# A change to a kernel

A Trainium2 kernel in raw Bass. Each change is traced through the code before it is run; then its result is given, and at the end why.

## The inputs

The reference program's inputs, by name, type and shape:

~~~text
L0_attn_hidden_states: float32 [16, 256, 128]
L0_attn_Wq: float32 [128, 128]
L0_attn_bq: float32 [128]
L0_attn_Wk: float32 [128, 128]
L0_attn_bk: float32 [128]
L0_attn_Wv: float32 [128, 128]
L0_attn_bv: float32 [128]
L0_ffn_norm1_w: float32 [128]
L0_ffn_norm2_w: float32 [128]
L0_ffn_Wq: float32 [128, 128]
L0_ffn_Wdkv: float32 [64, 128]
L0_ffn_Wuk: float32 [128, 64]
L0_ffn_Wuv: float32 [128, 64]
L0_ffn_Wo: float32 [128, 128]
L0_ffn_ln_g: float32 [64]
L0_ffn_ln_b: float32 [64]
L0_ffn_gate_w: float32 [4, 128]
L0_ffn_gate_b: float32 [4]
L0_ffn_W1: float32 [4, 512, 128]
L0_ffn_b1: float32 [4, 512]
L0_ffn_W2: float32 [4, 128, 512]
L0_ffn_b2: float32 [4, 128]
~~~

## The kernel

This version passes the check below. Parts that the changes do not touch are left out, as marked.

~~~python
import numpy as np
import concourse.bass as bass
from concourse import mybir
from contextlib import ExitStack
B, S, D = 16, 256, 128
P = 128
T = S // P
H, HD = 16, 8
L = 64
E, F = 4, 512
FC = F // P
PARTS = 3
STACK = PARTS * PARTS * HD
ROWS = STACK + PARTS
# ... lines 15 to 25 stand in the diff
        def sb(name, shape, dt=f32):
            return ctx.enter_context(nc.sbuf_tensor(name, shape, dt))
        def two(name, shape, dt=f32):
            return [sb(f"{name}{i}", shape, dt) for i in range(2)]
        def sem(name):
            return ctx.enter_context(nc.semaphore(name))
        def spread(ap, n):
            return ap.unsqueeze(len(ap.shape)).broadcast_to(tuple(ap.shape) + (n,))
        def past(v):
            return max(v, 0) if isinstance(v, int) else v
        ident = sb("ident", [P, P])
        ident16 = sb("ident16", [P, P], bf16)
        mask16 = sb("mask16", [P, 2, P], bf16)
        pool4 = sb("pool4", [P, T, P])
        rope = sb("rope", [P, 2, 2, T, 64])
        wa = sb("wa", [P, 3 * D])
        wb = sb("wb", [P, D + L])
# ... lines 43 to 45 left out
        n1w = sb("n1w", [P, 1])
        n2w = sb("n2w", [P, 1])
# ... lines 48 to 56 stand in the diff
        mhalf = sb("mhalf", [P, T])
        eps5 = sb("eps5", [P, T])
# ... lines 59 to 66 left out
        qkv = two("qkv", [P, T, 3 * D])
# ... lines 68 to 89 left out
        prob = two("prob", [P, HG, S + P])
        early = [t_[:, :, :].rearrange("p h q -> p (h q)") for t_ in prob]
# ... lines 92 to 97 stand in the diff
        oT = two("oT", [P, S])
        x1 = two("x1", [P, T, D])
# ... lines 100 to 106 stand in the diff
        sqk = two("sqk", [P, 2, T, 2])
# ... lines 108 to 110 left out
        klC = two("klC", [P, 2 * D])
# ... lines 112 to 131 stand in the diff
        m1 = ctx.enter_context(nc.psum_tensor("m1", [P, 512], f32))
# ... lines 133 to 139 stand in the diff
        bias_ready = sem("bias_ready")
# ... lines 141 to 183 left out
        o_ready = sem("o_ready")
# ... lines 185 to 191 left out
        z_ready = sem("z_ready")
        acc_ready = sem("acc_ready")
        zT_filled = sem("zT_filled")
        zT_ready = sem("zT_ready")
# ... lines 196 to 212 left out
        setup = sem("setup")
# ... lines 214 to 229 stand in the diff
            for b in (0, 1):
                step(b, b % 2)
            with eng.Fori(1, B // 2 - 1, 1) as i:
                for k in (0, 1):
                    b = 2 * i + k
                    step(b, k)
# ... lines 236 to 246 stand in the diff
                sp.wait_ge(l0_ready, past(2 * (b - 1)))
                sp.dma_start(x_in[p][:, :, :], dram["x"][bass.ds(b, 1)].rearrange("o (t p) d -> p (o t) d", p=P)
# ... lines 249 to 274 left out
            def step(b, p):
                if there(b, 2):
                    load_x(b + 2, p)
                if there(b, 1):
                    spread_qk(b + 1, 1 - p)
                spread_m(b, p, 0)
                spread_m(b, p, 1)
            def last():
                sp.wait_ge(pv_filled, 2 * B - 2)
# ... lines 284 to 295 stand in the diff
                return pool.tensor_tensor(o_, a, c, op)
            def layer_norm(b, p):
                n = 6 * b
                pool.wait_ge(mv_ready, 2 * b + 2)
                tt(ln[p][:, 0], mv[p][:, :, 1], eps5[:, :], ALU.add).then_inc(ln_ready, 1)
# ... lines 301 to 335 left out
            def rope_q(b, p):
                pool.wait_ge(projB_ready, b + 1)
                pool.wait_ge(qkT_filled, past(b - 1))
                tt(qs[p][:, :, :], qy[p][:, :, 0:D], spread(ln[p][:, 5], D), ALU.mult).then_inc(qrope_ready, 1)
                pool.wait_ge(qrope_ready, 3 * b + 1)
                rotate(qs[p], qrot[p], 0, qrope_ready, 3 * b + 2, p)
# ... lines 342 to 347 stand in the diff
                pool.wait_ge(qk_saved, past(SAVES * (b - 1)))
                tt(part[p][:, 1, :], res[p][:, :], zero[:, 0:1].broadcast_to((P, 2 * S)), ALU.add).then_inc(part2_ready, 1)
                pool.wait_ge(part2_ready, b + 1)
                pool.wait_ge(exp_filled, past(12 * (b - 1)))
# ... lines 352 to 356 left out
            def soft_k(b, p):
                pool.wait_ge(sqk_ready, 2 * b + 2)
                tt(kh[p][:, :, :], eqk[p][:, :, D:2 * D], spread(sqk[p][:, 1, :, 1], D), ALU.mult).then_inc(kh_ready, 1)
                pool.wait_ge(kh_ready, b + 1)
                tt(k3[p][:, :, :], kh[p][:, :, :], qkv[p][:, :, 2 * D:3 * D], ALU.mult).then_inc(k3_ready, 1)
# ... lines 362 to 367 stand in the diff
                pool.wait_ge(x1mv_ready, 2 * b + 2)
                tt(x1ln[p][:, 0], x1mv[p][:, :, 0], x1mv[p][:, :, 0], ALU.mult).then_inc(x1ln_ready, 1)
                pool.wait_ge(x1ln_ready, n + 1)
                tt(x1ln[p][:, 1], x1ln[p][:, 0], x1mv[p][:, :, 1], ALU.add).then_inc(x1ln_ready, 1)
                pool.wait_ge(x1ln_ready, n + 2)
                tt(x1ln[p][:, 2], x1ln[p][:, 1], eps6[:, :], ALU.add).then_inc(x1ln_ready, 1)
# ... lines 374 to 382 stand in the diff
                    layer_norm(b + 2, p)
                if there(b, 1):
                    parts(b + 1, q)
                    soft_k(b + 1, q)
                if there(b, -1):
                    finish(b - 1, q)
                if there(b, 2):
                    latent_scale(b + 2, p)
                    rope_q(b + 2, p)
# ... lines 392 to 409 stand in the diff
                        ones_at = bass.AP(tensor=a.tensor, offset=a.offset + HD,
                                          ap=[list(a.ap[0]), [H * P, T], [P + VW, HG], [1, 1]])
                        pool.memset(ones_at, 1.0).then_inc(setup, 1)
                pool.wait_ge(w_loaded, 16 * NW)
# ... lines 414 to 424 left out
                soft_shift(1, 1)
# ... lines 426 to 432 stand in the diff
                return act.activation(dst, src, ACT.Copy, scale=scale)
            def k_copy(b, p):
                act.wait_ge(k_filled, b + 1)
                act.wait_ge(krope_ready, past(2 * (b - 1)))
# ... lines 437 to 450 left out
            def evac(b, filled, ready, dst, src, n=1, k=0, scale=1.0):
                act.wait_ge(filled, n * b + k + 1)
                copy(dst, src, scale).then_inc(ready, 1)
# ... lines 454 to 470 left out
            def step(b, p):
# ... lines 472 to 495 left out
                if there(b, 1):
                    evac(b + 1, klC_filled, klC_ready, klC[q][:, :], m1[:, 0:2 * D])
                exp_chunk(b, p, 0, 3)
# ... lines 499 to 505 stand in the diff
                    evac(b + 1, mid_filled, mid_ready, mid[q][:, :], m1[:, 0:D])
# ... lines 507 to 522 left out
            def prologue():
# ... lines 524 to 535 left out
                evac(0, mid_filled, mid_ready, mid[0][:, :], m1[:, 0:D])
# ... lines 537 to 560 stand in the diff
                dve.wait_ge(src_ready, past(v))
# ... lines 562 to 588 left out
            def max_chunk(b, g, c, also=None, v=0):
                if also is not None:
                    dve.wait_ge(also, past(v))
                dve.wait_ge(max_filled, 12 * b + 6 * g + c + 1)
                if c == 0:
                    dve.wait_ge(msplit_ready, past(4 * (2 * b + g - 1)))
                if c < 2:
                    dst, src = nmax[g][:, 4 * c:4 * c + 4, 0], ps_max[c % 2][:, :].rearrange("p (h k) -> p h k", h=4)
                else:
                    dst, src = nmax[g][:, 2 * c - 4:2 * c - 2, 1], ps_max[c % 2][:, :].rearrange("p (h k) -> p h k", h=2)
                dve.tensor_reduce(dst, src, axis=AX.X, op=ALU.max, negate=True).then_inc(max_read, 1)
# ... lines 600 to 611 left out
            def pv_norm(b, p, g):
# ... lines 613 to 616 left out
                dve.tensor_tensor(o[p][:, :, g * HG:(g + 1) * HG, :], v[:, :, :, 0:HD], spread(rden[g][:, :, :], HD),
                                  ALU.mult).then_inc(o_ready, 1)
# ... lines 619 to 625 stand in the diff
            def residue1(b, p):
                dve.wait_ge(part1_ready, b + 1)
                dve.tensor_tensor(res[p][:, :], m0[:, :], part[p][:, 0, :], ALU.subtract).then_inc(res1_ready, 1)
# ... lines 629 to 638 stand in the diff
                if there(b, 2):
                    stats(x_in[p], bn[p], bn_ready, x_loaded, 16 * (b + 3))
                    max_chunk(b, 0, 1, bn_ready, 2 * (b + 3))
                    aggregate(bn[p], mv[p], mv_ready)
                else:
# ... lines 644 to 651 stand in the diff
                max_chunk(b, 1, 0)
                max_chunk(b, 1, 1)
                max_chunk(b, 1, 2)
                if there(b, 1):
                    soft_sum(b + 1, q)
                if there(b, -1):
                    pv_norm(b - 1, q, 1)
                max_chunk(b, 1, 3)
                max_chunk(b, 1, 4)
                if there(b, -1):
                    residual(b - 1, q)
                    max_chunk(b, 1, 5, x1bn_ready, 2 * b)
                    aggregate(x1bn[q], x1mv[q], x1mv_ready)
                else:
                    max_chunk(b, 1, 5)
                split_max(b, 1)
                if there(b, 2):
                    stats(qy[p][:, :, D:D + L], ybn[p], ybn_ready, projB_ready, b + 3)
# ... lines 670 to 675 stand in the diff
# ... lines 676 to 685 left out
            def prologue():
                dve.wait_ge(w_loaded, 16 * NW)
                for t_ in lat:
                    dve.memset(t_[:, :, L:P], 1.0)
# ... lines 690 to 695 stand in the diff
                chain = [0]
                def link(ins):
                    chain[0] += 1
                    ins.then_inc(bias_ready_v, 1)
# ... lines 700 to 717 left out
# ... lines 718 to 765 stand in the diff
                return pe.matmul(o_, lhsT, rhs, start=start, stop=stop)
            def xnT_(b, p):
                pe.wait_ge(xn_ready, 2 * b + 2)
                pe.wait_ge(res1_ready, b)
                for t in range(T):
                    ins = pe.transpose(m0[:, t * P:(t + 1) * P], xn[p][:, t, :], ident[:, :])
# ... lines 772 to 800 left out
            def max_chunk(b, p, g, c):
                n = 12 * b + 6 * g + c
                if c == 0:
                    pe.wait_ge(q_spread, PARTS * 16 * (b + 1))
                    pe.wait_ge(k_spread, PARTS * 16 * (b + 1))
                pe.wait_ge(max_read, past(n - 1))
                bank = ps_max[c % 2]
                t, nh, h0 = (0, 4, 4 * c) if c < 2 else (1, 2, 2 * c - 4)
                w = 512 // nh
                v = bank[:, :].rearrange("p (h k) -> p h k", h=nh)
                for i in range(nh):
                    col = (g * HG + h0 + i) * S
                    mm(bank[:, i * w:(i + 1) * w], qst[p][0:STACK, col + t * P:col + (t + 1) * P],
                             kst[p][0:STACK, col:col + w], start=(i == 0), stop=False)
                mm(v[:, :, t * P:(t + 1) * P], ident16[:, :], mask16[:, 0:1, :].broadcast_to((P, nh, P)),
                   start=False).then_inc(max_filled, 1)
# ... lines 817 to 831 left out
            def pv(b, p, g, heads):
# ... lines 833 to 836 left out
                for h in heads:
                    mm(ps_pv[:, 0:S], vals[p][:, 0, g * HG + h, :], prob[g][:, h, 0:S], start=(h == 0), stop=False)
                    ins = mm(ps_pv[:, P:S], vals[p][:, 1, g * HG + h, :], prob[g][:, h, S:S + P], start=False,
# ... lines 840 to 842 left out
            def v_(b, p):
                pe.wait_ge(l0_ready, 2 * b)
                pe.wait_ge(latT_ready, b + 1)
                for t in range(T):
                    ins = mm(m1[:, t * D:(t + 1) * D], latT[p][:, t * P:(t + 1) * P], wkv[:, D:2 * D])
# ... lines 848 to 855 stand in the diff
                    ins = pe.transpose(m2[:, t * P:(t + 1) * P], pvs[g][:, t * P:(t + 1) * P], ident[:, :])
                ins.then_inc(pvT_filled, 1)
            def oT_(b, p):
                pe.wait_ge(o_ready, 2 * b + 2)
                for t in range(T):
                    ins = pe.transpose(m2[:, t * P:(t + 1) * P], o[p][:, t, :, :].rearrange("p h d -> p (h d)"), ident[:, :])
                ins.then_inc(oT_filled, 1)
            def wo_(b, p):
                pe.wait_ge(oT_ready, b + 1)
                for t in range(T):
                    ins = mm(m2[:, t * D:(t + 1) * D], oT[p][:, t * P:(t + 1) * P], wo[:, :])
                ins.then_inc(wo_filled, 1)
# ... lines 868 to 875 stand in the diff
# ... lines 876 to 878 left out
            def eqT_(b, p):
# ... lines 880 to 882 left out
                for t in range(T):
                    ins = pe.transpose(m1[:, t * P:(t + 1) * P], eqk[p][:, t, 0:D], ident[:, :])
# ... lines 885 to 899 left out
            def l0_(b, p):
                pe.wait_ge(mid_ready, b + 1)
                for t in range(T):
                    ins = mm(m1[:, t * D:(t + 1) * D], eqT[p][:, t * P:(t + 1) * P], mid[p][:, :])
                ins.then_inc(l0_filled, 1)
            def step(b, p):
                q = 1 - p
                for c in range(6):
# ... lines 908 to 913 stand in the diff
# ... lines 914 to 955 left out
# ... lines 956 to 961 stand in the diff
# ... lines 962 to 974 left out
            def prologue():
# ... lines 976 to 989 left out
# ... lines 990 to 1028 stand in the diff
    pos = np.arange(S, dtype=f)[:, None]
    inv = (f(1.0) / f(10000.0) ** (np.arange(half, dtype=f) / f(half))).astype(f)
    ang = (pos * inv[None, :]).astype(f)
    rope = np.zeros((P, 2, 2, T, 64), f)
# ... lines 1033 to 1038 left out
    mask = np.stack([np.where(c > r, MASKED, 0.0), np.where(r > c, MASKED, 0.0)], 1).astype(f)
# ... lines 1040 to 1046 stand in the diff
    from concourse.bass_utils import run_bass_kernel_spmd as _run
    g = {k.replace("L0_", ""): np.asarray(v) for k, v in inputs.items()}
    by_dim = np.arange(D).reshape(H, HD).T.reshape(-1)
    rows = lambda a, n: np.broadcast_to(a.reshape(1, -1), (n, a.size))
# ... lines 1051 to 1053 left out
    a.update({
# ... lines 1055 to 1058 left out
        "n1w": g["ffn_norm1_w"][:, None], "n2w": g["ffn_norm2_w"][:, None],
# ... lines 1060 to 1068 stand in the diff
    for n, v in a.items():
        v = np.ascontiguousarray(v)
        arrays[f"in_{n}"] = v
# ... lines 1072 to 1077 stand in the diff
    return r.results[0]["out_0"]
~~~

## The check

Each version is built for the chip and then run in the instruction-level simulator with its race detector on. The run must end, and the outputs must be finite and agree with the reference within bounds. A version can fail by a data race, a semaphore race, a deadlock, NaN or inf, wrong values, a read of memory that it has not written, or a refusal by the build. The simulator fills memory that was never written with NaN and refuses most reads of bytes that still belong to an earlier tile.

## Change 1, to the kernel above

~~~diff
--- before.py
+++ after.py
@@ -15,11 +15,15 @@
 HG = H // 2
 VW = P // HG
 NTOK = B * S
-GT = 512
+REGION = NTOK + P
+NT = NTOK // P + E - 1
+ROW = 2 * D + 1
+NOBODY = 2 * NTOK
 MASKED = -1e38
+PLAN = 16
 SAVES = 3 * 16
 def build(nc, dram, out):
-    f32, bf16 = mybir.dt.float32, mybir.dt.bfloat16
+    f32, bf16, u32 = mybir.dt.float32, mybir.dt.bfloat16, mybir.dt.uint32
     ALU, ACT, AX = mybir.AluOpType, mybir.ActivationFunctionType, mybir.AxisListType
     ctx = ExitStack()
     with ctx:
@@ -48,9 +52,19 @@
         wo = sb("wo", [P, D])
         gate = sb("gate", [P, E])
         gate_b = sb("gate_b", [P, E])
+        b2b = sb("b2b", [P, E, D])
+        tri16 = sb("tri16", [P, P], bf16)
+        all16 = sb("all16", [P, P], bf16)
+        first = sb("first", [P, E])
+        region = sb("region", [P, E])
+        taken = sb("taken", [P, E])
+        token = sb("token", [P, B * T])
+        steps128 = sb("steps128", [P, NTOK // P])
+        tile_no = sb("tile_no", [P, NT])
+        pad_row = sb("pad_row", [P, ROW])
         part_row = sb("part_row", [PARTS, PARTS])
         ones16 = sb("ones16", [PARTS, P], bf16)
-        NBIAS = 3 * D + E * D
+        NBIAS = 3 * D
         bias16 = sb("bias16", [PARTS, NBIAS], bf16)
         b1c = sb("b1c", [P, E, FC])
         zero = sb("zero", [P, 1])
@@ -92,6 +106,7 @@
         brow = early[0][0:PARTS, 0:NBIAS]
         btmp = early[0][0:PARTS, NBIAS:3 * NBIAS].rearrange("p (i n) -> p i n", i=2)
         mask_raw = early[1][:, 0:2 * P].rearrange("p (i n) -> p i n", i=2)
+        tri_raw = early[1][:, 2 * P + 2 * NBIAS:3 * P + 2 * NBIAS]
         bpart = early[1][0:PARTS, 2 * P:2 * P + PARTS * NBIAS // 2].bitcast(bf16).rearrange("p (i n) -> p i n", i=PARTS)
         rden = two("rden", [P, T, HG])
         o = two("o", [P, T, H, HD])
@@ -100,7 +115,8 @@
         x1bn = two("x1bn", [P, T, 6])
         x1mv = two("x1mv", [P, T, 2])
         x1ln = two("x1ln", [P, 4, T])
-        z = two("z", [P, T, D])
+        rows = two("rows", [P, T, ROW])
+        zT = two("zT", [P, S])
         nqk = two("nqk", [P, T, 2])
         qks = two("qks", [P, T, 2 * D])
         eqk = two("eqk", [P, T, 2 * D])
@@ -112,20 +128,41 @@
         gram = two("gram", [P, D])
         mid = two("mid", [P, D])
         accx = two("accx", [P, T, D])
-        acc_all = sb("acc_all", [P, B * T, D])
-        zT_all = sb("zT_all", [P, NTOK])
-        NG, GTILES = NTOK // GT, GT // P
-        zg = [qkv[i][:, :, :].rearrange("p t n -> p (t n)")[:, 0:GT] for i in range(2)]
-        hT = [prob[i][:, :, :].rearrange("p h q -> p (h q)")[:, k * GT:(k + 1) * GT] for i in range(2) for k in range(6)]
+        lg = sb("lg", [P, T, E])
+        lmax = sb("lmax", [P, T])
+        hit = sb("hit", [P, T, E])
+        pref = sb("pref", [P, T, E])
+        pmax = sb("pmax", [P, T])
+        top16 = two("top16", [P, T, E], bf16)
+        cand = sb("cand", [P, T, E])
+        chosen = sb("chosen", [P, T, E])
+        slot = sb("slot", [P, T])
+        slot_u = two("slot_u", [P, T], u32)
+        count = sb("count", [P, E])
+        over = sb("over", [P, E, NTOK // P])
+        tiles = sb("tiles", [P, E])
+        ends = sb("ends", [P, E])
+        jump = sb("jump", [P, E])
+        passed = sb("passed", [P, E, NT])
+        jumps = sb("jumps", [P, E, NT])
+        expert_f = sb("expert_f", [P, NT])
+        jumped = sb("jumped", [P, NT])
+        inside = sb("inside", [P, NT])
+        expert_u = sb("expert_u", [P, NT], u32)
+        start_u = sb("start_u", [P, NT], u32)
+        pad_u = sb("pad_u", [P, E], u32)
         experts_w = vals[0][:, :, :, :].rearrange("p t h n -> p (t h n)")
         w1 = experts_w[:, 0:E * F].rearrange("p (e f) -> p e f", e=E)
-        w2 = experts_w[:, E * F:2 * E * F].rearrange("p (e c d) -> p e c d", e=E, c=FC)
-        hT += [t_[i][:, :, :].rearrange("p t n -> p (t n)") for t_ in (eqk, qks) for i in range(2)]
-        lg = sb("lg", [P, GTILES, E])
-        lmax = sb("lmax", [P, GTILES])
-        hit = sb("hit", [P, GTILES, E])
-        open_ = sb("open_", [P, GTILES, E])
-        top = sb("top", [P, GTILES, E])
+        w2 = experts_w[:, E * F:2 * E * F].rearrange("p (e f) -> p e f", e=E)
+        tile_in = two("tile_in", [P, ROW])
+        ztT = two("ztT", [P, P])
+        w1c = two("w1c", [P, F])
+        b1x = two("b1x", [P, FC])
+        w2c = two("w2c", [P, F])
+        hT = two("hT", [P, FC, P])
+        y = two("y", [P, D])
+        sum_out = two("sum_out", [P, D])
+        out_row = two("out_row", [P, 1], u32)
         ps_max = [ctx.enter_context(nc.psum_tensor(f"ps_max{i}", [P, 512], f32)) for i in range(2)]
         ps_exp = [ctx.enter_context(nc.psum_tensor(f"ps_exp{i}", [P, 512], f32)) for i in range(2)]
         m0 = ctx.enter_context(nc.psum_tensor("m0", [P, 512], f32))
@@ -133,7 +170,6 @@
         m2 = ctx.enter_context(nc.psum_tensor("m2", [P, 512], f32))
         ps_pv = ctx.enter_context(nc.psum_tensor("ps_pv", [P, 512], f32))
         m1h = m1[:, :].bitcast(bf16)
-        up_banks = [ps_exp[0], ps_exp[1], m2, ps_pv]
         w_loaded = sem("w_loaded")
         w_ready = sem("w_ready")
         moe_loaded = sem("moe_loaded")
@@ -214,16 +250,27 @@
         out_stored = sem("out_stored")
         bias_ready_v = sem("bias_ready_v")
         lnb_filled = sem("lnb_filled")
-        zg_ready = sem("zg_ready")
         gate_filled = sem("gate_filled")
-        lg_ready = sem("lg_ready")
         top_ready = sem("top_ready")
+        rank_filled = sem("rank_filled")
+        slot_ready = sem("slot_ready")
+        row_scattered = sem("row_scattered")
+        plan_ready = sem("plan_ready")
+        pad_stored = sem("pad_stored")
+        tile_loaded0 = sem("tile_loaded0")
+        tile_loaded1 = sem("tile_loaded1")
+        ztT_filled = sem("ztT_filled")
+        ztT_ready = sem("ztT_ready")
+        w1c_ready = sem("w1c_ready")
+        w2c_ready = sem("w2c_ready")
         up_filled = sem("up_filled")
         relu_a = sem("relu_a")
         relu_v = sem("relu_v")
         down_filled = sem("down_filled")
-        mix_ready = sem("mix_ready")
-        NW = 17
+        out_row_ready = sem("out_row_ready")
+        y_ready = sem("y_ready")
+        sum_ready = sem("sum_ready")
+        NW = 25
         block = ctx.enter_context(nc.Block())
         def steps(eng, step, prologue, last):
             prologue()
@@ -236,11 +283,21 @@
             for b in (B - 2, B - 1):
                 step(b, b % 2)
             last()
+        def tile_steps(eng, step):
+            for t in (0, 1):
+                step(t, t % 2, 0)
+            with eng.Fori(1, NT // 2, 1) as i:
+                for k in (0, 1):
+                    step(2 * i + k, k, i)
+            step(NT - 1, (NT - 1) % 2, NT // 2)
+        def more(t):
+            return not isinstance(t, int) or t + 1 < NT
         def there(b, ahead):
             return not isinstance(b, int) or 0 <= b + ahead < B
         @block.sync
         def _(sp):
-            pairs = [(ident, "ident"), (mask_raw, "mask"), (pool4, "pool4"), (rope, "rope"), (wa, "wa"), (wb, "wb"),
+            pairs = [(ident, "ident"), (mask_raw, "mask"), (tri_raw, "tri"), (b2b, "b2b"), (first, "first"),
+                     (region, "region"), (taken, "region"), (token, "token"), (steps128, "steps128"), (tile_no, "tile_no"), (pool4, "pool4"), (rope, "rope"), (wa, "wa"), (wb, "wb"),
                      (n1w, "n1w"), (n2w, "n2w"), (wo, "wo"), (gate, "gate"), (gate_b, "gate_b"),
                      (part_row, "part_row"), (brow, "brow"), (b1c, "b1c"), (ln_g, "ln_g"), (ln_b, "ln_b")]
             def load_x(b, p):
@@ -284,12 +341,21 @@
                 sp.dma_start(w1, dram["w1"]).then_inc(moe_loaded, 16)
                 sp.dma_start(w2, dram["w2"]).then_inc(moe_loaded, 16)
             steps(sp, step, prologue, last)
-            out_t = out.rearrange("b (t p) d -> p (b t) d", p=P)
-            with sp.Fori(0, NG, 1) as g:
-                sp.wait_ge(mix_ready, (g + 1) * GTILES * E)
-                sp.dma_start(out_t[:, bass.ds(g * GTILES, GTILES), :],
-                             acc_all[:, bass.ds(g * GTILES, GTILES), :]).then_inc(out_stored, 16)
-            sp.wait_ge(out_stored, 16 * NG)
+            zs = dram["by_expert"]
+            sp.wait_ge(row_scattered, 2 * 16 * B)
+            sp.dma_start(zs[E * REGION:E * REGION + P, :], pad_row[:, :]).then_inc(pad_stored, 16)
+            sp.wait_ge(plan_ready, PLAN)
+            for e in range(E):
+                pad = sp.value_load(pad_u[0:1, e:e + 1], min_val=0, max_val=E * REGION - P)
+                sp.dma_start(zs[bass.ds(pad, P), :], pad_row[:, :]).then_inc(pad_stored, 16)
+            sp.wait_ge(pad_stored, 16 * (E + 1))
+            def load_tile(t, k, i):
+                row = sp.value_load(start_u[0:1, bass.ds(t, 1)], min_val=0, max_val=E * REGION)
+                if not isinstance(t, int) or t >= 2:
+                    sp.wait_ge(sum_ready, t - 1)
+                sp.dma_start(tile_in[k][:, :], zs[bass.ds(row, P), :]).then_inc((tile_loaded0, tile_loaded1)[k], 16)
+            tile_steps(sp, load_tile)
+            sp.wait_ge(out_stored, 16 * NT)
         @block.gpsimd
         def _(pool):
             def tt(o_, a, c, op):
@@ -342,6 +408,7 @@
             def rope_k(b, p):
                 pool.wait_ge(k_ready, b + 1)
                 pool.wait_ge(qrope_ready, 3 * b + 3)
+                pool.wait_ge(row_scattered, past(2 * 16 * (b - 4) + 16))
                 rotate(kraw[p], krot[p], 1, krope_ready, 2 * b + 1, p)
             def parts(b, p):
                 pool.wait_ge(res1_ready, b + 1)
@@ -362,6 +429,9 @@
             def late_xn(b, p):
                 pool.wait_ge(x1_ready, past(b - 1))
                 pool.wait_ge(xn_ready, 2 * b + 2)
+                pool.wait_ge(slot_ready, past(5 * (b - 2)))
+                pool.wait_ge(acc_ready, past(2 * (b - 2)))
+                pool.wait_ge(row_scattered, past(2 * 16 * (b - 3)))
                 tt(xnl[p][:, :, :], xn[p][:, :, :], zero[:, 0:1].unsqueeze(2).broadcast_to((P, T, D)), ALU.add).then_inc(xnl_ready, 1)
             def finish(b, p):
                 n = 4 * b
@@ -374,9 +444,19 @@
                 pool.wait_ge(x1ln_ready, n + 3)
                 tt(x1ln[p][:, 3], x1ln[p][:, 2], mhalf[:, :], ALU.pow).then_inc(x1ln_ready, 1)
                 pool.wait_ge(x1ln_ready, n + 4)
-                tt(z[p][:, :, :], x1[p][:, :, :], spread(x1ln[p][:, 3], D), ALU.mult).then_inc(z_ready, 1)
+                pool.wait_ge(row_scattered, past(2 * 16 * (b - 1)))
+                tt(rows[p][:, :, 0:D], x1[p][:, :, :], spread(x1ln[p][:, 3], D), ALU.mult).then_inc(z_ready, 1)
                 pool.wait_ge(l0_ready, 2 * b + 2)
-                tt(acc_all[:, bass.ds(b * T, T), :], accx[p][:, :, :], x1[p][:, :, :], ALU.add).then_inc(acc_ready, 1)
+                tt(rows[p][:, :, D:2 * D], accx[p][:, :, :], x1[p][:, :, :], ALU.add).then_inc(acc_ready, 1)
+                tt(rows[p][:, :, 2 * D], token[:, bass.ds(b * T, T)], zero[:, 0:1].broadcast_to((P, T)),
+                   ALU.add).then_inc(acc_ready, 1)
+            def scatter(b, p, t):
+                if isinstance(b, int):
+                    pool.wait_ge(slot_ready, 5 * (b + 1))
+                    pool.wait_ge(acc_ready, 2 * (b + 1))
+                    pool.wait_ge(row_scattered, 16 * (2 * b + t))
+                pool.indirect_dma_start(dram["by_expert"], bass.IndirectOffsetOnAxis(slot_u[p][:, t:t + 1], 0),
+                                        rows[p][:, t, :], None).then_inc(row_scattered, 16)
             def step(b, p):
                 q = 1 - p
                 if there(b, 2):
@@ -392,18 +472,24 @@
                     soft_shift(b + 2, p)
                 if there(b, 1):
                     late_xn(b + 1, q)
+                if there(b, -2):
+                    scatter(b - 2, p, 0)
                 if there(b, 2):
                     rope_k(b + 2, p)
+                if there(b, -2):
+                    scatter(b - 2, p, 1)
             def prologue():
+                pool.memset(pad_row[:, 0:2 * D], 0.0).then_inc(setup, 1)
+                pool.memset(pad_row[:, 2 * D:ROW], float(NOBODY)).then_inc(setup, 1)
                 for t_, v in ((zero, 0.0), (mhalf, -0.5), (eps5, 1e-5), (eps6, 1e-6)):
                     pool.memset(t_[:, :], v).then_inc(setup, 1)
                 for i in range(2):
-                    pool.wait_ge(setup, 4 + i)
+                    pool.wait_ge(setup, 6 + i)
                     pool.memset(kst[i][64:ROWS, :], 1.0).then_inc(setup, 1)
                 for i in range(2):
-                    pool.wait_ge(setup, 6 + i)
+                    pool.wait_ge(setup, 8 + i)
                     pool.memset(vals[i][:, :, :, :], 0.0).then_inc(setup, 1)
-                pool.wait_ge(setup, 8)
+                pool.wait_ge(setup, 10)
                 for t_ in vals:
                     for g in range(2):
                         a = t_[:, :, g * HG:(g + 1) * HG, :]
@@ -426,7 +512,28 @@
                 rope_k(1, 1)
             def last():
                 finish(B - 1, 1)
+                for b in (B - 2, B - 1):
+                    for t in range(T):
+                        scatter(b, b % 2, t)
             steps(pool, step, prologue, last)
+            tokens = pool.to_reg(NTOK - 1)
+            by_token = out.rearrange("b s d -> (b s) d")
+            def store(k):
+                pool.indirect_dma_start(by_token, bass.IndirectOffsetOnAxis(out_row[k][:, 0:1], 0), sum_out[k][:, :],
+                                        None, bounds_check=tokens, oob_is_err=False).then_inc(out_stored, 16)
+            def add_rest(t, k, i):
+                pool.wait_ge(y_ready, t + 1)
+                if not isinstance(t, int) or t >= 1:
+                    pool.wait_ge(sum_ready, t)
+                if not isinstance(t, int) or t >= 2:
+                    pool.wait_ge(out_stored, 16 * (t - 1))
+                tt(sum_out[k][:, :], y[k][:, :], tile_in[k][:, D:2 * D], ALU.add).then_inc(sum_ready, 1)
+                if not isinstance(t, int) or t >= 1:
+                    store(1 - k)
+            tile_steps(pool, add_rest)
+            pool.wait_ge(sum_ready, NT)
+            pool.wait_ge(out_stored, 16 * (NT - 1))
+            store((NT - 1) % 2)
         @block.scalar
         def _(act):
             def copy(dst, src, scale=1.0):
@@ -499,7 +606,7 @@
                 if there(b, 1):
                     evac(b + 1, gram_filled, gram_ready, gram[q][:, :], m1[:, 0:D])
                 if there(b, -1):
-                    evac(b - 1, zT_filled, zT_ready, zT_all[:, bass.ds((b - 1) * S, S)], m2[:, 0:S],
+                    evac(b - 1, zT_filled, zT_ready, zT[q][:, :], m2[:, 0:S],
                          scale=n2w[:, 0:1])
                 exp_chunk(b, p, 0, 4)
                 if there(b, 1):
@@ -537,24 +644,32 @@
             def last():
                 pv_copy(B - 1, 1)
                 evac(B - 1, oT_filled, oT_ready, oT[1][:, :], m2[:, 0:S])
-                evac(B - 1, zT_filled, zT_ready, zT_all[:, (B - 1) * S:B * S], m2[:, 0:S],
+                evac(B - 1, zT_filled, zT_ready, zT[1][:, :], m2[:, 0:S],
                      scale=n2w[:, 0:1])
             steps(act, step, prologue, last)
-            def experts(g, p):
-                act.wait_ge(zT_ready, B)
-                act.wait_ge(up_filled, past((g - 1) * E * FC))
-                copy(zg[p], zT_all[:, bass.ds(g * GT, GT)]).then_inc(zg_ready, 1)
-                for n in range(0, E * FC, 2):
-                    act.wait_ge(up_filled, g * E * FC + n + 1)
-                    if n == 0:
-                        act.wait_ge(down_filled, g * GTILES)
-                    act.activation(hT[n], up_banks[n % 4][:, :], ACT.Relu,
-                                   bias=b1c[:, n // FC, n % FC:n % FC + 1]).then_inc(relu_a, 1)
-            experts(0, 0)
-            experts(1, 1)
-            with act.Fori(1, NG // 2, 1) as i:
-                experts(2 * i, 0)
-                experts(2 * i + 1, 1)
+            def fetch(t, k):
+                e = act.value_load(expert_u[0:1, bass.ds(t, 1)], min_val=0, max_val=E - 1)
+                if not isinstance(t, int) or t >= 2:
+                    act.wait_ge(up_filled, t - 1)
+                    act.wait_ge(relu_v, t - 1)
+                copy(w1c[k][:, :], w1[:, bass.ds(e, 1), :].rearrange("p o f -> p (o f)")).then_inc(w1c_ready, 1)
+                copy(b1x[k][:, :], b1c[:, bass.ds(e, 1), :].rearrange("p o f -> p (o f)")).then_inc(w1c_ready, 1)
+                act.wait_ge(ztT_filled, t + 1)
+                copy(ztT[k][:, :], m0[:, 0:P], n2w[:, 0:1]).then_inc(ztT_ready, 1)
+            def half_relu(t, k, i):
+                if more(t):
+                    fetch(t + 1, 1 - k)
+                act.wait_ge(up_filled, t + 1)
+                act.wait_ge(w1c_ready, 2 * t + 2)
+                if not isinstance(t, int) or t >= 2:
+                    act.wait_ge(down_filled, t - 1)
+                for c in range(FC // 2):
+                    ins = act.activation(hT[k][:, c, :], ps_exp[k][:, c * P:(c + 1) * P], ACT.Relu, bias=b1x[k][:, c:c + 1])
+                ins.then_inc(relu_a, 1)
+            act.wait_ge(plan_ready, PLAN)
+            act.wait_ge(moe_loaded, 2 * 16)
+            fetch(0, 0)
+            tile_steps(act, half_relu)
         @block.vector
         def _(dve):
             def stats(src, st, st_ready, src_ready, v):
@@ -619,7 +734,7 @@
             def residual(b, p):
                 dve.wait_ge(wo_filled, b + 1)
                 dve.wait_ge(xnl_ready, b + 1)
-                dve.wait_ge(acc_ready, past(b - 1))
+                dve.wait_ge(acc_ready, past(2 * (b - 1)))
                 dve.tensor_tensor(x1[p][:, :, :], m2[:, 0:S].rearrange("p (t n) -> p t n", t=T), xnl[p][:, :, :],
                                   ALU.add).then_inc(x1_ready, 1)
                 stats(x1[p], x1bn[p], x1bn_ready, x1_ready, b + 1)
@@ -629,10 +744,39 @@
             def landmark_out(b, p):
                 dve.wait_ge(l0_filled, b + 1)
                 dve.wait_ge(sqk_ready, 2 * b + 2)
-                dve.wait_ge(acc_ready, past(b - 1))
+                dve.wait_ge(acc_ready, past(2 * (b - 1)))
                 for t in range(T):
                     dve.scalar_tensor_tensor(accx[p][:, t, :], m1[:, t * D:(t + 1) * D], sqk[p][:, 1, t, 0:1],
                                              x_in[p][:, t, :], ALU.mult, ALU.add).then_inc(l0_ready, 1)
+            def pick(b, p):
+                n = 6 * b
+                dve.wait_ge(gate_filled, b + 1)
+                dve.tensor_tensor(lg[:, :, :], m2[:, 0:T * E].rearrange("p (t e) -> p t e", e=E),
+                                  gate_b[:, :].unsqueeze(1).broadcast_to((P, T, E)), ALU.add).then_inc(top_ready, 1)
+                dve.wait_ge(top_ready, n + 1)
+                dve.tensor_reduce(lmax[:, :], lg[:, :, :], axis=AX.X, op=ALU.max).then_inc(top_ready, 1)
+                dve.wait_ge(top_ready, n + 2)
+                dve.tensor_tensor(hit[:, :, :], lg[:, :, :], spread(lmax[:, :], E), ALU.is_ge).then_inc(top_ready, 1)
+                dve.wait_ge(top_ready, n + 3)
+                dve.tensor_tensor(pref[:, :, :], hit[:, :, :], first[:, :].unsqueeze(1).broadcast_to((P, T, E)),
+                                  ALU.mult).then_inc(top_ready, 1)
+                dve.wait_ge(top_ready, n + 4)
+                dve.tensor_reduce(pmax[:, :], pref[:, :, :], axis=AX.X, op=ALU.max).then_inc(top_ready, 1)
+                dve.wait_ge(top_ready, n + 5)
+                dve.tensor_tensor(top16[p][:, :, :], pref[:, :, :], spread(pmax[:, :], E), ALU.is_ge).then_inc(top_ready, 1)
+            def place(b, p):
+                n = 5 * b
+                dve.wait_ge(rank_filled, b + 1)
+                dve.wait_ge(slot_ready, n)
+                dve.tensor_tensor(cand[:, :, :], m2[:, 0:T * E].rearrange("p (t e) -> p t e", e=E),
+                                  taken[:, :].unsqueeze(1).broadcast_to((P, T, E)), ALU.add).then_inc(slot_ready, 1)
+                dve.wait_ge(slot_ready, n + 1)
+                dve.tensor_tensor(taken[:, :], m2[:, T * E:(T + 1) * E], taken[:, :], ALU.add).then_inc(slot_ready, 1)
+                dve.tensor_tensor(chosen[:, :, :], cand[:, :, :], top16[p][:, :, :], ALU.mult).then_inc(slot_ready, 1)
+                dve.wait_ge(slot_ready, n + 3)
+                dve.tensor_reduce(slot[:, :], chosen[:, :, :], axis=AX.X, op=ALU.add).then_inc(slot_ready, 1)
+                dve.wait_ge(slot_ready, n + 4)
+                dve.tensor_copy(slot_u[p][:, :], slot[:, :]).then_inc(slot_ready, 1)
             def step(b, p):
                 q = 1 - p
                 max_chunk(b, 0, 0)
@@ -644,8 +788,11 @@
                     max_chunk(b, 0, 1)
                 if there(b, 1):
                     residue1(b + 1, q)
-                for c in range(2, 6):
+                for c in range(2, 5):
                     max_chunk(b, 0, c)
+                if there(b, -2):
+                    place(b - 2, p)
+                max_chunk(b, 0, 5)
                 split_max(b, 0)
                 if there(b, 2):
                     normalise(b + 2, p)
@@ -670,6 +817,8 @@
                     soft_max(b + 2, p)
                     aggregate(ybn[p], ymv[p], ymv_ready)
                     latent(b + 2, p)
+                if there(b, -1):
+                    pick(b - 1, q)
                 if there(b, 1):
                     landmark_out(b + 1, q)
                 pv_norm(b, p, 0)
@@ -690,6 +839,8 @@
                 for t_ in nmp:
                     dve.memset(t_[:, :], 0.0)
                 dve.memset(ones16[:, :], 1.0)
+                dve.memset(all16[:, :], 1.0)
+                dve.tensor_copy(tri16[:, :], tri_raw)
                 dve.tensor_copy(ident16[:, :], ident[:, :])
                 dve.tensor_copy(mask16[:, :, :], mask_raw[:, :, :])
                 dve.tensor_scalar(wb[:, :], wb[:, :], n1w[:, 0:1], None, ALU.mult)
@@ -718,48 +869,65 @@
                 soft_max(1, 1)
                 landmark_out(0, 0)
             def last():
+                place(B - 2, 0)
                 pv_norm(B - 1, 1, 1)
                 residual(B - 1, 1)
                 dve.wait_ge(x1bn_ready, 2 * B)
                 aggregate(x1bn[1], x1mv[1], x1mv_ready)
+                pick(B - 1, 1)
+                place(B - 1, 1)
             steps(dve, step, prologue, last)
-            def experts(g):
-                n = 7 * g
-                dve.wait_ge(gate_filled, g + 1)
-                dve.tensor_tensor(lg[:, :, :], m0[:, 0:GTILES * E].rearrange("p (t e) -> p t e", e=E),
-                                  gate_b[:, :].unsqueeze(1).broadcast_to((P, GTILES, E)), ALU.add).then_inc(top_ready, 1)
-                dve.wait_ge(top_ready, n + 1)
-                dve.tensor_reduce(lmax[:, :], lg[:, :, :], axis=AX.X, op=ALU.max).then_inc(top_ready, 1)
-                dve.wait_ge(top_ready, n + 2)
-                dve.tensor_tensor(hit[:, :, :], lg[:, :, :], spread(lmax[:, :], E), ALU.is_ge).then_inc(top_ready, 1)
-                dve.wait_ge(top_ready, n + 3)
-                dve.tensor_scalar(open_[:, :, 1], hit[:, :, 0], -1.0, 1.0, ALU.mult, ALU.add).then_inc(top_ready, 1)
-                for e in (2, 3):
-                    dve.wait_ge(top_ready, n + 2 + e)
-                    dve.tensor_tensor(open_[:, :, e], open_[:, :, e - 1], hit[:, :, e - 1], ALU.is_gt).then_inc(top_ready, 1)
-                dve.wait_ge(top_ready, n + 6)
-                dve.tensor_tensor(top[:, :, :], hit[:, :, :], open_[:, :, :], ALU.mult).then_inc(top_ready, 1)
-                for k in range(1, E * FC, 2):
-                    dve.wait_ge(up_filled, g * E * FC + k + 1)
-                    if k == 1:
-                        dve.wait_ge(down_filled, g * GTILES)
-                    dve.tensor_scalar(hT[k], up_banks[k % 4][:, :], b1c[:, k // FC, k % FC:k % FC + 1], 0.0,
-                                      ALU.add, ALU.max).then_inc(relu_v, 1)
-                for t in range(GTILES):
-                    dve.wait_ge(down_filled, g * GTILES + t + 1)
-                    if t == 0:
-                        dve.wait_ge(top_ready, n + 7)
-                    for e in range(E):
-                        if not (t == 0 and e == 0):
-                            dve.wait_ge(mix_ready, (g * GTILES + t) * E + e)
-                        a = acc_all[:, bass.ds(g * GTILES + t, 1), :].rearrange("p o d -> p (o d)")
-                        dve.scalar_tensor_tensor(a, ps_max[t % 2][:, e * D:(e + 1) * D], top[:, t, e:e + 1], a,
-                                                 ALU.mult, ALU.add).then_inc(mix_ready, 1)
-            dve.wait_ge(acc_ready, B)
-            dve.memset(open_[:, :, 0], 1.0)
-            experts(0)
-            with dve.Fori(1, NG, 1) as g:
-                experts(g)
+            def plan(ins, n):
+                ins.then_inc(plan_ready, 1)
+                dve.wait_ge(plan_ready, n)
+            dve.wait_ge(slot_ready, 5 * B)
+            dve.tensor_copy(pad_u[:, :], taken[:, :]).then_inc(plan_ready, 1)
+            plan(dve.tensor_tensor(count[:, :], taken[:, :], region[:, :], ALU.subtract), 2)
+            plan(dve.tensor_tensor(over[:, :, :], spread(count[:, :], NTOK // P),
+                                   steps128[:, :].unsqueeze(1).broadcast_to((P, E, NTOK // P)), ALU.is_gt), 3)
+            plan(dve.tensor_reduce(tiles[:, :], over[:, :, :], axis=AX.X, op=ALU.add), 4)
+            dve.tensor_scalar(jump[:, :], tiles[:, :], float(-P), float(REGION), ALU.mult, ALU.add).then_inc(plan_ready, 1)
+            plan(dve.tensor_copy(ends[:, 0:1], tiles[:, 0:1]), 6)
+            for e in range(1, E):
+                plan(dve.tensor_tensor(ends[:, e:e + 1], ends[:, e - 1:e], tiles[:, e:e + 1], ALU.add), 6 + e)
+            plan(dve.tensor_tensor(passed[:, :, :], tile_no[:, :].unsqueeze(1).broadcast_to((P, E, NT)),
+                                   spread(ends[:, :], NT), ALU.is_ge), 10)
+            dve.tensor_reduce(expert_f[:, :], passed[:, 0:E - 1, :].rearrange("p e n -> p n e"), axis=AX.X,
+                              op=ALU.add).then_inc(plan_ready, 1)
+            dve.tensor_scalar(inside[:, :], tile_no[:, :], ends[:, E - 1:E], float(P), ALU.min, ALU.mult).then_inc(plan_ready, 1)
+            plan(dve.tensor_tensor(jumps[:, :, :], passed[:, :, :], spread(jump[:, :], NT), ALU.mult), 13)
+            dve.tensor_copy(expert_u[:, :], expert_f[:, :]).then_inc(plan_ready, 1)
+            plan(dve.tensor_reduce(jumped[:, :], jumps[:, :, :].rearrange("p e n -> p n e"), axis=AX.X, op=ALU.add), 15)
+            plan(dve.tensor_tensor(start_u[:, :], jumped[:, :], inside[:, :], ALU.add), PLAN)
+            def fetch(t, k):
+                e = dve.value_load(expert_u[0:1, bass.ds(t, 1)], min_val=0, max_val=E - 1)
+                if not isinstance(t, int) or t >= 2:
+                    dve.wait_ge(down_filled, t - 1)
+                dve.tensor_copy(w2c[k][:, :], w2[:, bass.ds(e, 1), :].rearrange("p o f -> p (o f)")).then_inc(w2c_ready, 1)
+            def half_relu(t, k, i):
+                if more(t):
+                    fetch(t + 1, 1 - k)
+                dve.wait_ge(up_filled, t + 1)
+                dve.wait_ge(w1c_ready, 2 * t + 2)
+                if not isinstance(t, int) or t >= 2:
+                    dve.wait_ge(down_filled, t - 1)
+                for c in range(FC // 2, FC):
+                    ins = dve.tensor_scalar(hT[k][:, c, :], ps_exp[k][:, c * P:(c + 1) * P], b1x[k][:, c:c + 1], 0.0,
+                                            ALU.add, ALU.max)
+                ins.then_inc(relu_v, 1)
+                dve.wait_ge((tile_loaded0, tile_loaded1)[k], 16 * (i + 1))
+                if not isinstance(t, int) or t >= 2:
+                    dve.wait_ge(out_stored, 16 * (t - 1))
+                dve.tensor_copy(out_row[k][:, :], tile_in[k][:, 2 * D:ROW]).then_inc(out_row_ready, 1)
+                e = dve.value_load(expert_u[0:1, bass.ds(t, 1)], min_val=0, max_val=E - 1)
+                dve.wait_ge(down_filled, t + 1)
+                if not isinstance(t, int) or t >= 2:
+                    dve.wait_ge(sum_ready, t - 1)
+                dve.tensor_tensor(y[k][:, :], ps_max[k][:, 0:D], b2b[:, bass.ds(e, 1), :].rearrange("p o d -> p (o d)"),
+                                  ALU.add).then_inc(y_ready, 1)
+            dve.wait_ge(moe_loaded, 2 * 16)
+            fetch(0, 0)
+            tile_steps(dve, half_relu)
         @block.tensor
         def _(pe):
             def mm(o_, lhsT, rhs, start=True, stop=True):
@@ -848,8 +1016,9 @@
                 ins.then_inc(v_filled, 1)
             def pvT_(b, g):
                 if g == 0:
-                    pe.wait_ge(zT_ready, b)
+                    pe.wait_ge(top_ready, past(6 * b - 5))
                 else:
+                    pe.wait_ge(slot_ready, past(5 * b - 3))
                     pe.wait_ge(o_ready, 2 * b + 1)
                 pe.wait_ge(pvs_ready, 2 * b + g + 1)
                 for t in range(T):
@@ -868,8 +1037,21 @@
             def zT_(b, p):
                 pe.wait_ge(z_ready, b + 1)
                 for t in range(T):
-                    ins = pe.transpose(m2[:, t * P:(t + 1) * P], z[p][:, t, :], ident[:, :])
+                    ins = pe.transpose(m2[:, t * P:(t + 1) * P], rows[p][:, t, 0:D], ident[:, :])
                 ins.then_inc(zT_filled, 1)
+            def gate_(b, p):
+                pe.wait_ge(zT_ready, b + 1)
+                for t in range(T):
+                    ins = mm(m2[:, t * E:(t + 1) * E], zT[p][:, t * P:(t + 1) * P], gate[:, :])
+                ins.then_inc(gate_filled, 1)
+            def rank_(b, p, bank_free):
+                pe.wait_ge(o_ready, bank_free)
+                pe.wait_ge(top_ready, 6 * (b + 1))
+                to, all_ = m2[:, 0:T * E], m2[:, T * E:(T + 1) * E]
+                mm(to, tri16[:, :], top16[p][:, :, :].rearrange("p t e -> p (t e)"), stop=False)
+                mm(m2[:, E:2 * E], all16[:, :], top16[p][:, 0, :], start=False)
+                mm(all_, all16[:, :], top16[p][:, 0, :], stop=False)
+                mm(all_, all16[:, :], top16[p][:, 1, :], start=False).then_inc(rank_filled, 1)
             def mT_(b, g):
                 pe.wait_ge(v_ready, (b + 2) if there(b, 1) else B)
                 pe.wait_ge(l0_ready, 2 * (b + 1))
@@ -908,6 +1090,8 @@
                     max_chunk(b, p, 0, c)
                     if c == 1 and there(b, 1):
                         qkT(b + 1, q)
+                    if c == 3 and there(b, -2):
+                        rank_(b - 2, p, 2 * b - 1)
                     if there(b, -1):
                         pv(b - 1, q, 1, (c,))
                 max_chunk(b, p, 1, 0)
@@ -956,6 +1140,8 @@
                 exp_chunk(b, p, 0, 5)
                 if there(b, 1):
                     l0_(b + 1, q)
+                if there(b, -1):
+                    gate_(b - 1, q)
                 if there(b, 2):
                     latT_(b + 2, p)
                 exp_chunk(b, p, 1, 0)
@@ -990,39 +1176,40 @@
                 l0_(0, 0)
             def last():
                 pv(B - 1, 1, 1, tuple(range(HG)))
+                rank_(B - 2, 0, 2 * B - 1)
                 pvT_(B - 1, 1)
                 oT_(B - 1, 1)
                 wo_(B - 1, 1)
                 zT_(B - 1, 1)
+                gate_(B - 1, 1)
+                rank_(B - 1, 1, 2 * B)
             steps(pe, step, prologue, last)
-            def experts(g, p):
-                pe.wait_ge(zg_ready, g + 1)
-                pe.wait_ge(top_ready, 7 * g)
-                for t in range(GTILES):
-                    ins = mm(m0[:, t * E:(t + 1) * E], zg[p][:, t * P:(t + 1) * P], gate[:, :])
-                ins.then_inc(gate_filled, 1)
-                pe.wait_ge(moe_loaded, 2 * 16)
-                for n in range(E * FC):
-                    k = g * (E * FC // 2) + n // 2 - 1
-                    pe.wait_ge((relu_a, relu_v)[n % 2], past(k))
-                    mm(up_banks[n % 4][:, :], w1[:, n // FC, (n % FC) * P:(n % FC + 1) * P],
-                       zg[p]).then_inc(up_filled, 1)
-                pe.wait_ge(relu_a, (g + 1) * (E * FC // 2))
-                pe.wait_ge(relu_v, (g + 1) * (E * FC // 2))
-                for t in range(GTILES):
-                    pe.wait_ge(mix_ready, past((g * GTILES + t - 1) * E))
-                    bank = ps_max[t % 2]
-                    for e in range(E):
-                        o_ = bank[:, e * D:(e + 1) * D]
-                        for c in range(FC):
-                            mm(o_, hT[e * FC + c][:, t * P:(t + 1) * P], w2[:, e, c, :], start=(c == 0), stop=False)
-                        ins = mm(o_, ones16[:, :], bias16[:, (3 + e) * D:(4 + e) * D], start=False)
-                    ins.then_inc(down_filled, 1)
-            experts(0, 0)
-            experts(1, 1)
-            with pe.Fori(1, NG // 2, 1) as i:
-                experts(2 * i, 0)
-                experts(2 * i + 1, 1)
+            def up(t, k, i):
+                pe.wait_ge((tile_loaded0, tile_loaded1)[k], 16 * (i + 1))
+                if not isinstance(t, int) or t >= 1:
+                    pe.wait_ge(ztT_ready, t)
+                pe.transpose(m0[:, 0:P], tile_in[k][:, 0:D], ident[:, :]).then_inc(ztT_filled, 1)
+                pe.wait_ge(w1c_ready, 2 * (t + 1))
+                pe.wait_ge(ztT_ready, t + 1)
+                if not isinstance(t, int) or t >= 2:
+                    pe.wait_ge(relu_a, t - 1)
+                    pe.wait_ge(relu_v, t - 1)
+                for c in range(FC):
+                    ins = mm(ps_exp[k][:, c * P:(c + 1) * P], w1c[k][:, c * P:(c + 1) * P], ztT[k][:, :])
+                ins.then_inc(up_filled, 1)
+            def up_down(t, k, i):
+                if more(t):
+                    up(t + 1, 1 - k, i + k)
+                pe.wait_ge(relu_a, t + 1)
+                pe.wait_ge(relu_v, t + 1)
+                pe.wait_ge(w2c_ready, t + 1)
+                if not isinstance(t, int) or t >= 2:
+                    pe.wait_ge(y_ready, t - 1)
+                for c in range(FC):
+                    ins = mm(ps_max[k][:, 0:D], hT[k][:, c, :], w2c[k][:, c * D:(c + 1) * D], start=(c == 0), stop=(c == FC - 1))
+                ins.then_inc(down_filled, 1)
+            up(0, 0, 0)
+            tile_steps(pe, up_down)
 def constants():
     f = np.float32
     half = HD // 2
@@ -1040,7 +1227,10 @@
     pool4 = np.zeros((P, T, P), f)
     for t in range(T):
         pool4[np.arange(P), t, (t * P + np.arange(P)) // (S // L)] = L / S
-    return {"ident": np.eye(P, dtype=f), "mask": mask, "pool4": pool4, "rope": rope,
+    every = lambda v: np.broadcast_to(np.asarray(v, f)[None, :], (P, len(v)))
+    return {"tri": (r < c).astype(f), "first": every(E - np.arange(E)), "region": every(REGION * np.arange(E)),
+            "token": (np.arange(B * T)[None, :] * P + r).astype(f), "steps128": every(P * np.arange(NTOK // P)),
+            "tile_no": every(np.arange(NT)), "ident": np.eye(P, dtype=f), "mask": mask, "pool4": pool4, "rope": rope,
             "part_row": np.eye(PARTS, dtype=f)}
 def kernel(**inputs):
     import concourse.bacc as _bacc
@@ -1060,9 +1250,10 @@
         "ln_g": g["ffn_ln_g"][:, None], "ln_b": lnb,
         "wo": g["ffn_Wo"].T, "gate": g["ffn_gate_w"].T, "gate_b": rows(g["ffn_gate_b"], P),
         "w1": g["ffn_W1"].transpose(2, 0, 1),
-        "w2": g["ffn_W2"].reshape(E, D, FC, P).transpose(3, 0, 2, 1),
+        "w2": g["ffn_W2"].reshape(E, D, FC, P).transpose(3, 0, 2, 1).reshape(P, E, F),
+        "b2b": np.broadcast_to(g["ffn_b2"][None], (P, E, D)),
         "b1c": g["ffn_b1"].reshape(E, FC, P).transpose(2, 0, 1),
-        "brow": rows(np.concatenate([g["attn_bq"], g["attn_bk"], g["attn_bv"], g["ffn_b2"].reshape(-1)]), PARTS),
+        "brow": rows(np.concatenate([g["attn_bq"], g["attn_bk"], g["attn_bv"]]), PARTS),
     })
     nc = _bacc.Bacc("TRN2", target_bir_lowering=False, num_devices=1)
     arrays, dram = {}, {}
@@ -1072,6 +1263,7 @@
         dram[n] = nc.dram_tensor(f"in_{n}", v.shape, mybir.dt.from_np(v.dtype), kind="ExternalInput").ap()
     for n, parts in (("q_parts", 2 * PARTS - 1), ("k_parts", PARTS)):
         dram[n] = nc.dram_tensor(n, (2, parts, P * S), mybir.dt.bfloat16, kind="Internal").ap()
+    dram["by_expert"] = nc.dram_tensor("by_expert", (E * REGION + P, ROW), mybir.dt.float32, kind="Internal").ap()
     out = nc.dram_tensor("out_0", (B, S, D), mybir.dt.float32, kind="ExternalOutput").ap()
     build(nc, dram, out)
     r = _run(nc, [arrays], core_ids=[0])
~~~

### Trace

1. Hunks, in order.
- Constants: `REGION`=4224, `NT`=35, `ROW`=257, `NOBODY`=8192, `PLAN`=16.
- SBUF: `acc_all`, `zT_all`, `z` go. `rows`, `zT`, plan buffers, `tile_in`, `w1c`, `w2c`, `hT`, `y`, `sum_out`, `out_row` come. `NBIAS` shrinks and `tri_raw` aliases `early[1]`.
- `up_banks` goes, new semaphores come, `NW` 17→25. `tile_steps` is added.
- Sync: pads, plan loads, `load_tile`.
- Pool: `rows`, `scatter`, two more `setup` memsets, `add_rest`.
- Scalar: `zT`, `fetch`, half of the ReLU on `ps_exp[k]`.
- Vector: `pick`, `place`, `plan`, the other half of the ReLU, `y`.
- Tensor: `gate_`, `rank_` on `m2`; `up`, `up_down` on `m0`, `ps_exp`, `ps_max`.
- Host: constants, `b2b`, `by_expert`.

2. Loads and aliases. The printed pairs grow from 16 to 24 while `NW` goes from 17 to 25, so the same single unseen load remains. `tri_raw` covers columns 1024 to 1152 of `early[1]`. `bpart` ends at 256+576=832, so they are disjoint. The `tri16` copy sits in the Vector prologue beside the `mask16` copy. SBUF falls by about 34 KiB of large buffers and grows by somewhat less; no total is needed.

3. Pool `setup`. Two memsets plus four give 6, then waits 6, 7, 8, 9 and 10 follow the count. Any wait on `setup` in the left-out lines cannot be read here.

4. `m2` in the pipeline. In step b, `rank_(b-2)` waits `o_ready` 2b-1, which is `pv_norm(b-1,·,0)`, the consumer of the preceding `pvT_(b-1,0)`. Then `pvT_(b-1,1)` waits `slot_ready` 5(b-1)-3 = 5(b-2)+2, the second read of `m2` in `place(b-2)`. `gate_(b-1)` waits `zT_ready` b, and `pvT_(b,0)` waits `top_ready` 6b-5, the first operation of `pick(b-1)`. For b=2 the values are 3, 2 and 7. In `last`, `rank_(14)` waits 31, `pvT_(15,1)` waits 72, and `rank_(15)` waits 32 and 96. Each use is ordered.

5. Does the second `start` in `rank_` destroy the first group? `to` is finished by `mm(m2[:, E:2 * E], ..., start=False)` before `mm(all_, ..., stop=False)` starts. The Trainium skill's PSUM page says that `first_mm` clears bits, not data, so the finished ranks stay. `all_` then sums both tiles. `tri` with r<c gives an exclusive prefix.

6. Could `pick` or `place` block? Vector reaches `pick(b-1)` after `latent(b+2)`. Tensor needs `l0_(b+1)` and then `gate_(b-1)`, and `latT_(b+2)` comes after that and waits only on earlier Vector work. `place(b-2)` follows `max_chunk(b,0,4)`; Tensor issues `rank_` after chunk 3, and its conditions come from step b-1. No cycle appears in the printed lines.

7. Scatter ordering. In the Fori, `scatter(b-2)` has no waits of its own. `late_xn(b+1)` precedes it and waits `slot_ready` 5(b-1), `acc_ready` 2(b-1) and `row_scattered` 32(b-2). `rope_k(b+2)` then waits 32(b-2)+16 before the second half. At b=2 these are 5, 2, 0 and 16; at b=13 they are 60, 24, 352 and 368. Steps 14 and 15 use Python ints, so `scatter` waits by itself. `finish(b)` waits 32(b-1), so `rows[p]` is free of `scatter(b-2)`. `slot_u[p]` is free through `rank_` → `pick` → `gate_` → `z_ready` → that same wait.

8. Plan arithmetic. Increments run 1 (`pad_u`), 2, 3, 4, 5 (`jump`), 6, 7 to 9 (`ends`), 10, 11, 12, 13, 14, 15, 16, which matches `PLAN`. A start is e·4224 + 128·(t − earlier tiles); past the end it is 16896, and 16896+128=17024 is the row count. The largest pad is 3·4224+4096=16768, equal to its bound. At most 32+3=35 tiles exist. The 128 pad rows cover every tail, and `E*REGION` rows are written by the first pad, so no unwritten row is read. SP waits `row_scattered` 512 and then `pad_stored` 80 before the loads.

9. Tile loop. `tile_steps` runs t=0,1, then i=1..16 (t=2..33), then t=34 with i=17. `up(t + 1, 1 - k, i + k)` gives t=2 the wait 32 on `tile_loaded0`, and t=34 the wait 288: both match. `load_tile` waits `sum_ready` t-1. `add_rest(t)` stores t-1 after `sum_ready` t and `out_stored` 16(t-1). The final store waits 16·34 and SP waits 16·35. Vector's `out_stored` 16(t-1) concerns store t-2, issued in `add_rest(t-1)`. No block is found. Tokens 8192 exceed `tokens`=4095 and are dropped.

10. Buffer reuse there. `fetch(t)` waits `up_filled` t-1 and `relu_v` t-1 before `w1c[k]`, `b1x[k]`, `ztT[k]`. `hT[k]` and `w2c[k]` wait `down_filled` t-1. `m0` is rewritten after `ztT_ready` t. `ps_exp[k]` is rewritten after `relu_a` and `relu_v` t-1, and `ps_max[k]` after `y_ready` t-1. All hold against the Tensor engine.

11. Do Scalar and Vector share a bank at one time? `ps_exp[k]` is `[P, 512]` f32, 2 KiB per partition: one whole bank. Scalar runs `act.activation(hT[k][:, c, :], ps_exp[k][:, c * P:(c + 1) * P], ...)` for c=0,1. Vector runs `dve.tensor_scalar(hT[k][:, c, :], ps_exp[k][:, c * P:(c + 1) * P], ...)` for c=2,3. Both span all 128 partitions.

12. What orders those two? At t=0 Scalar waits `up_filled` 1 and `w1c_ready` 2; Vector waits exactly the same values. Neither waits `relu_a` or `relu_v` for this tile. At t=2, `fetch(3)` has Scalar wait `relu_v` 2, which is tile 1, not tile 2. At t=34 `fetch` is skipped and both start on `up_filled` 35. Hence no line separates the two readers of one bank.

13. Is disjoint columns enough? The PSUM page of the Trainium skill says no: Scalar and Vector reads on one bank and quadrant collide, reads against reads and disjoint columns included. The removed code gave Scalar even and Vector odd entries of `up_banks`, which were different banks. The new halves put both into one.

14. Weighing. Routing, plan, DRAM ordering and slot counts close by printed lines. The fault found is the unordered shared bank of `ps_exp[k]`, first met at tile 0. What stays uncertain is whether the checker counts a read against a read, and the unseen `setup` waits. The forecast is a PSUM bank conflict between the two ReLU halves.

Verdict before the run: it fails with a data race (chance of passing: 42 in 100).

### Result

The version failed with a data race.

~~~text
PsumBankConflict: PSUM bank conflict (core 0): Activation READ(ps_exp0) and the earlier DVE READ(ps_exp0) both use PSUM bank 2, partitions 0-31, and nothing orders them: the earlier instruction is DVE instruction #966 and engine Activation is only synchronized with DVE instructions through #962.
Prior Instruction I-2837 : DVE TensorScalarPtr out=[dt.float32@hT0_set+384:[[512, 128], [1, 128]]] in=[dt.float32@ps_exp0_set+384:[[512, 128], [1, 128]], dt.float32@b1x0_set+3:[[4, 128], [1, 1]], 0] op0=AluOpType.add reverse0=False op1=AluOpType.max reverse1=False apply_transpose=False is_tensor_scalar_addr=False is_scalar_tensor_tensor=False is_tensor_tensor_scan=False negate_second_output=False  update:S[relu_v]++1
Current Instruction I-1705 : ACT Activation wait:S[w1c_ready]>=2 out=[dt.float32@hT0_set:[[512, 128], [1, 128]]] in=[dt.float32@ps_exp0_set:[[512, 128], [1, 128]], dt.float32@b1x0_set:[[4, 128], [1, 1]], 1, 0] func=ActivationFunctionType.Relu 
~~~

## Trying a fix

Steps 11 to 13 found it: Activation's READ of `ps_exp0` is unordered with DVE's `TensorScalarPtr` READ at +384, both in PSUM bank 2. DVE #966 is c=3, beyond the synchronized #962. Each half needs its own bank; `m2` and `ps_pv` are idle then and keep the two engines parallel.

~~~diff
--- before.py
+++ after.py
@@ -171,4 +171,5 @@
         ps_pv = ctx.enter_context(nc.psum_tensor("ps_pv", [P, 512], f32))
         m1h = m1[:, :].bitcast(bf16)
+        up_late = [m2, ps_pv]
         w_loaded = sem("w_loaded")
         w_ready = sem("w_ready")
@@ -913,5 +914,5 @@
                     dve.wait_ge(down_filled, t - 1)
                 for c in range(FC // 2, FC):
-                    ins = dve.tensor_scalar(hT[k][:, c, :], ps_exp[k][:, c * P:(c + 1) * P], b1x[k][:, c:c + 1], 0.0,
+                    ins = dve.tensor_scalar(hT[k][:, c, :], up_late[k][:, c * P:(c + 1) * P], b1x[k][:, c:c + 1], 0.0,
                                             ALU.add, ALU.max)
                 ins.then_inc(relu_v, 1)
@@ -1196,5 +1197,6 @@
                     pe.wait_ge(relu_v, t - 1)
                 for c in range(FC):
-                    ins = mm(ps_exp[k][:, c * P:(c + 1) * P], w1c[k][:, c * P:(c + 1) * P], ztT[k][:, :])
+                    bank = (ps_exp if c < FC // 2 else up_late)[k]
+                    ins = mm(bank[:, c * P:(c + 1) * P], w1c[k][:, c * P:(c + 1) * P], ztT[k][:, :])
                 ins.then_inc(up_filled, 1)
             def up_down(t, k, i):
~~~

Scalar now reads only `ps_exp[k]` and Vector only `up_late[k]`, while the waits on `relu_a` and `relu_v` still guard both before reuse. The first write to `m2` follows `place(B - 1, 1)` through `plan_ready` and `tile_loaded0`; `ps_pv` is likely free through `pvs_ready`. No PSUM is added and no count changes. The remaining risk is a second fault in the long tile phase or the scatter, which the first message may have hidden. Chance of passing: 69 in 100.

The patched version failed with a data race.

~~~text
RaceCondition: Single-core race (core 0)
WRITE(b1x0) without proper synchronization with prior op READ(b1x0) which is Activation instruction #552, but this WRITE is only synchronized with Activation instructions through #548.
Prior Instruction I-1705 : ACT Activation wait:S[w1c_ready]>=2 out=[dt.float32@hT0_set:[[512, 128], [1, 128]]] in=[dt.float32@ps_exp0_set:[[512, 128], [1, 128]], dt.float32@b1x0_set:[[4, 128], [1, 1]], 1, 0] func=ActivationFunctionType.Relu 
Current Instruction I-1731 : ACT Activation out=[dt.float32@b1x0_set:[[4, 128], [1, 4]]] in=[dt.float32@b1c_set:R[Activation_tmp_1729][[16, 128], [1, 4]], 0, 1, 0] func=ActivationFunctionType.Copy  update:S[w1c_ready]++1
~~~

### A second try, on top of the first

The `PsumBankConflict` is gone; a fault it hid now shows, and the first cause stands. I-1731 is the copy into `b1x[0]` by `fetch(2, 0)`; its source carries a register, as `value_load` gives. Activation #552, I-1705, is a ReLU of `half_relu(0, 0, 0)` that reads `b1x[0]` as bias, and this WRITE is synchronized only through #548. `fetch(2)` waits `up_filled` 1 and `relu_v` 1: tile 0's up matmuls and Vector's half, never Scalar's own half. Change 1 brought both the recycled `b1x` and the incomplete guard. A repair must wait for tile t-2's last Scalar ReLU, which raises `relu_a` to t-1. Elsewhere, `w1c` and `ztT` follow `up_filled`, `hT` and `w2c` follow `down_filled`, `y` follows `sum_ready`, and `out_row` and `sum_out` follow `out_stored`.

~~~diff
--- before.py
+++ after.py
@@ -653,4 +653,5 @@
                 if not isinstance(t, int) or t >= 2:
                     act.wait_ge(up_filled, t - 1)
+                    act.wait_ge(relu_a, t - 1)
                     act.wait_ge(relu_v, t - 1)
                 copy(w1c[k][:, :], w1[:, bass.ds(e, 1), :].rearrange("p o f -> p (o f)")).then_inc(w1c_ready, 1)
~~~

`fetch(t)` is called in `half_relu(t - 1)`, after `half_relu(t - 2)` has issued its `relu_a` increment, so the wait on t-1 is met by earlier work and cannot deadlock. It covers both Scalar ReLUs of tile t-2, since the last carries the increment, and adds no increment anywhere. The run reached tile 2's fetch, so the pipeline and the plan have passed. What remains is a fault later in the tile loop, around the indirect stores or the dropped rows, or wrong values. Chance of passing: 77 in 100.

The patched version passed the check.

The passing run confirms both repairs together: ReLU halves in separate banks, and `relu_a` guarding `b1x[k]`. The bank split alone did not pass, the `relu_a` wait was not run without it, and the patched version was not run on a chip. It cures both reported faults. The two halves keep their overlap; what is given up is `m2` and `ps_pv` as free banks in the tile loop, and Scalar's freedom to start `fetch(t)` before its ReLUs of tile t-2 complete. The printed lines show no other place to mend. That `ps_pv` is free through `pvs_ready` rested on left-out lines and was marked likely.

## Why change 1 failed

The deciding rule is on the Trainium skill's PSUM page and in the first message: two engines may not use one bank and quadrant at once, reads against reads and disjoint columns included. Before the change, even `n` of `up_banks[n % 4]` gave Scalar `ps_exp[0]` and `m2`, and odd `n` gave Vector `ps_exp[1]` and `ps_pv`.

The second fault has its own rule: in this check a later write by a Scalar compute instruction is not ordered after an earlier Scalar compute instruction's read by program order alone. It needs a wait that covers that read, or an explicit drain. Before the change, Scalar read its biases straight from `b1c`, which the expert loop did not rewrite, so no such wait was needed. The run shows this second fault only as the check counts it; whether a chip would be harmed by it is not shown here.

A chip can be harmed by the first fault if the two reads overlap in time: the PSUM page measured `PSUM_COLLISION` on 20 of 20 executes for Scalar and Vector reads, with mostly wrong data. This kernel on a chip: not run.

The trace in hindsight. The forecast was right. Steps 11 to 13 decided it and hold. The message settles one doubt of step 14: the checker does count a read against a read. Any unseen `setup` waits of step 3, left open there, are met in the passing run, since the patched version leaves the `setup` lines alone. Step 6's claim of no cycle covers the printed lines only. Step 10 names the `relu_v` wait, which covers Vector's reads of `b1x[k]`, but does not treat Scalar's own reads of it; its closing sentence is limited to the Tensor engine. The second run reported exactly those reads once the bank conflict was gone, and the patched version waits `relu_a` for them.

To carry over. When work on a PSUM tile is split between Scalar and Vector, check that each engine's share lies in its own bank or quadrant, or that a wait orders them; disjoint columns and two reads are no protection. When a buffer is recycled, check for each of its readers, the engine that rewrites it included, a wait or, for that engine's own reads, an explicit drain.
